# Hand-over of the last attention output tile from ScalarE to VectorE: scaling, high half and low half from PSUM bank VB

A Trainium2 kernel in raw Bass, reviewed for correctness before it was run.

## The reference

~~~python
import numpy as np
import jax
import jax.numpy as jnp
def _softmax(x, axis=-1):
    return jax.nn.softmax(x, axis=axis)
def _gelu(x):
    return jax.nn.gelu(x, approximate=True)
def _silu(x):
    return jax.nn.silu(x)
def _sigmoid(x):
    return jax.nn.sigmoid(x)
def _layernorm(x, axis=-1, eps=1e-05):
    m = jnp.mean(x, axis=axis, keepdims=True)
    v = jnp.var(x, axis=axis, keepdims=True)
    return (x - m) / jnp.sqrt(v + eps)
def _scatter_add(tgt, idx, src, axis=0):
    return tgt.at[idx].add(src)
def _segment_sum(src, seg, n):
    return jax.ops.segment_sum(src, seg, n)
kernel_name = 'mk_sandwich_d1_jaxref_r8_c21502'
def setup_inputs(seed: int=0):
    np.random.seed(seed)
    _w = jnp.asarray
    def _L0_attn_setup():
        import jax, jax.numpy as jnp
        import numpy as np
        Q_DIM = 512
        N_HEADS = 32
        HEAD_DIM = 128
        INNER = N_HEADS * HEAD_DIM
        EPS = 1e-06
        def rms_norm(x, w):
            xf = x.astype(jnp.float32)
            var = jnp.mean(xf * xf, axis=-1, keepdims=True)
            return (w.astype(jnp.float32) * xf * jax.lax.rsqrt(var + EPS)).astype(x.dtype)
        key = jax.random.key(seed)
        ks = jax.random.split(key, 12)
        s = 1.0 / np.sqrt(Q_DIM)
        return {'hidden_states': jax.random.normal(ks[0], (2, 256, Q_DIM), dtype=jnp.float32), 'Wq': jax.random.normal(ks[1], (Q_DIM, INNER), dtype=jnp.float32) * s, 'bq': jnp.zeros((INNER,), dtype=jnp.float32), 'Wk': jax.random.normal(ks[2], (Q_DIM, INNER), dtype=jnp.float32) * s, 'bk': jnp.zeros((INNER,), dtype=jnp.float32), 'Wv': jax.random.normal(ks[3], (Q_DIM, INNER), dtype=jnp.float32) * s, 'bv': jnp.zeros((INNER,), dtype=jnp.float32), 'Wo': jax.random.normal(ks[4], (INNER, Q_DIM), dtype=jnp.float32) * s, 'bo': jnp.zeros((Q_DIM,), dtype=jnp.float32), 'gq': jnp.ones((INNER,), dtype=jnp.float32), 'gk': jnp.ones((INNER,), dtype=jnp.float32)}
    _L0_attn_in = _L0_attn_setup()
    def _L0_ffn_setup():
        import jax, jax.numpy as jnp
        import numpy as np
        MAX_THRESHOLD = 1.0 / 8.0
        SCALING = 32.0 / 16.0
        key = jax.random.key(seed)
        ks = jax.random.split(key, 8)
        B_, S, D, O, E, R = (4, 256, 512, 512, 8, 16)
        sd = 1.0 / np.sqrt(D)
        return {'x': jax.random.normal(ks[0], (B_, S, D), jnp.float32), 'W_base': jax.random.normal(ks[1], (O, D), jnp.float32) * sd, 'b_base': jax.random.normal(ks[2], (O,), jnp.float32) * 0.01, 'W_gate': jax.random.normal(ks[3], (E, D), jnp.float32) * sd, 'W_thr': jax.random.normal(ks[4], (1, D), jnp.float32) * sd, 'b_thr': jax.random.normal(ks[5], (1,), jnp.float32) * 0.01, 'A': jax.random.normal(ks[6], (E, R, D), jnp.float32) * sd, 'B': jax.random.normal(ks[7], (O,), jnp.float32)[None, :, None] * jnp.zeros((E, O, R), jnp.float32) + jax.random.normal(jax.random.fold_in(key, 7), (E, O, R), jnp.float32) * (1.0 / np.sqrt(R))}
    _L0_ffn_in = _L0_ffn_setup()
    _d = {'L0_attn_hidden_states': _L0_attn_in['hidden_states'], 'L0_attn_Wq': _L0_attn_in['Wq'], 'L0_attn_bq': _L0_attn_in['bq'], 'L0_attn_Wk': _L0_attn_in['Wk'], 'L0_attn_bk': _L0_attn_in['bk'], 'L0_attn_Wv': _L0_attn_in['Wv'], 'L0_attn_bv': _L0_attn_in['bv'], 'L0_attn_Wo': _L0_attn_in['Wo'], 'L0_attn_bo': _L0_attn_in['bo'], 'L0_attn_gq': _L0_attn_in['gq'], 'L0_attn_gk': _L0_attn_in['gk'], 'L0_ffn_W_base': _L0_ffn_in['W_base'], 'L0_ffn_b_base': _L0_ffn_in['b_base'], 'L0_ffn_W_gate': _L0_ffn_in['W_gate'], 'L0_ffn_W_thr': _L0_ffn_in['W_thr'], 'L0_ffn_b_thr': _L0_ffn_in['b_thr'], 'L0_ffn_A': _L0_ffn_in['A'], 'L0_ffn_B': _L0_ffn_in['B']}
    _x0 = _d['L0_attn_hidden_states']
    _d['L0_attn_hidden_states'] = jax.random.normal(jax.random.fold_in(jax.random.key(seed), 1), (2, 512, 512), dtype=_x0.dtype)
    del _x0
    return _d
def reference(L0_attn_hidden_states, L0_attn_Wq, L0_attn_bq, L0_attn_Wk, L0_attn_bk, L0_attn_Wv, L0_attn_bv, L0_attn_Wo, L0_attn_bo, L0_attn_gq, L0_attn_gk, L0_ffn_W_base, L0_ffn_b_base, L0_ffn_W_gate, L0_ffn_W_thr, L0_ffn_b_thr, L0_ffn_A, L0_ffn_B):
    def _L0_attn_ref(hidden_states, Wq, bq, Wk, bk, Wv, bv, Wo, bo, gq, gk):
        import jax, jax.numpy as jnp
        import numpy as np
        Q_DIM = 512
        N_HEADS = 32
        HEAD_DIM = 128
        INNER = N_HEADS * HEAD_DIM
        EPS = 1e-06
        def rms_norm(x, w):
            xf = x.astype(jnp.float32)
            var = jnp.mean(xf * xf, axis=-1, keepdims=True)
            return (w.astype(jnp.float32) * xf * jax.lax.rsqrt(var + EPS)).astype(x.dtype)
        B, S, _ = hidden_states.shape
        q = hidden_states @ Wq + bq
        k = hidden_states @ Wk + bk
        v = hidden_states @ Wv + bv
        q = rms_norm(q, gq)
        k = rms_norm(k, gk)
        q = q.reshape(B, S, N_HEADS, HEAD_DIM).transpose(0, 2, 1, 3)
        k = k.reshape(B, S, N_HEADS, HEAD_DIM).transpose(0, 2, 1, 3)
        v = v.reshape(B, S, N_HEADS, HEAD_DIM).transpose(0, 2, 1, 3)
        scale = 1.0 / np.sqrt(HEAD_DIM)
        attn = jnp.einsum('bhqd,bhkd->bhqk', q.astype(jnp.float32), k.astype(jnp.float32)) * scale
        attn = jax.nn.softmax(attn, axis=-1)
        out = jnp.einsum('bhqk,bhkd->bhqd', attn, v.astype(jnp.float32))
        out = out.transpose(0, 2, 1, 3).reshape(B, S, INNER).astype(hidden_states.dtype)
        return out @ Wo + bo
    def _L0_ffn_ref(x, W_base, b_base, W_gate, W_thr, b_thr, A, B):
        import jax, jax.numpy as jnp
        import numpy as np
        MAX_THRESHOLD = 1.0 / 8.0
        SCALING = 32.0 / 16.0
        base = jnp.einsum('bsd,od->bso', x, W_base) + b_base
        D = x.shape[-1]
        xf = x.reshape(-1, D)
        gate_logits = jax.nn.softmax(xf @ W_gate.T, axis=-1)
        thresholds = jax.nn.sigmoid(xf @ W_thr.T + b_thr) * MAX_THRESHOLD
        adapted = gate_logits - thresholds
        selected = (adapted >= 0).astype(x.dtype)
        weights = adapted * selected
        wsum = jnp.sum(weights, axis=-1, keepdims=True)
        wsum = jnp.where(wsum == 0, jnp.ones_like(wsum), wsum)
        weights = weights / wsum
        h = jnp.einsum('nd,erd->ner', xf, A)
        moe = jnp.einsum('ner,ne,eor->no', h, weights, B) * SCALING
        out = base + moe.reshape(base.shape)
        return out
    x = L0_attn_hidden_states
    x = x + _layernorm(_L0_attn_ref(_layernorm(x, axis=-1), L0_attn_Wq, L0_attn_bq, L0_attn_Wk, L0_attn_bk, L0_attn_Wv, L0_attn_bv, L0_attn_Wo, L0_attn_bo, L0_attn_gq, L0_attn_gk), axis=-1)
    x = x + _layernorm(_L0_ffn_ref(_layernorm(x, axis=-1), L0_ffn_W_base, L0_ffn_b_base, L0_ffn_W_gate, L0_ffn_W_thr, L0_ffn_b_thr, L0_ffn_A, L0_ffn_B), axis=-1)
    return x
_drawn_inputs = setup_inputs
def setup_inputs(seed=0):
    import zlib
    import numpy as np
    out = dict(_drawn_inputs(seed))
    spreads = {'L0_attn_bq': (0.0, 0.1),
     'L0_attn_bk': (0.0, 0.8),
     'L0_attn_bv': (0.0, 0.1),
     'L0_attn_bo': (0.0, 0.1),
     'L0_attn_gq': (1.0, 0.2),
     'L0_attn_gk': (1.0, 0.2)}
    factors = {'L0_ffn_b_base': 8.0}
    for name, (base, spread) in spreads.items():
        noise = np.random.default_rng([zlib.crc32(name.encode()), seed]).standard_normal(out[name].shape)
        drawn = base * np.exp(spread * noise) if base else spread * noise
        out[name] = jnp.asarray(drawn.astype(out[name].dtype))
    for name, factor in factors.items():
        out[name] = (out[name] * factor).astype(out[name].dtype)
    return out
~~~

## The kernel before

This version failed with a data race:

~~~text
PsumBankConflict: PSUM bank conflict (core 0): Activation READ(ps) and the earlier DVE READ(ps) both use PSUM bank 6, partitions 0-31, and nothing orders them: the earlier instruction is DVE instruction #1415 and engine Activation is only synchronized with DVE instructions through #1402. Two engines may not access one 2048-byte PSUM bank within the same 32-partition quadrant at the same time, reads included and whether or not their bytes overlap (here partitions 0-127 on DVE and 0-127 on Activation): the bank is one single-ported RAM per partition and the hardware does not arbitrate. On trn2 the NEFF runs to completion and NRT reports TRAINIUM_NC_ERROR_TYPE_PSUM_COLLISION (NRT_EXEC_COMPLETED_WITH_ERR, code 1004), a colliding read can return corrupted data and a colliding Activation or DVE write is mostly dropped; measured for every pairing of a PE write, an Activation read or write and a DVE read or write in one block, clean across quadrants and across banks. Order the two with a semaphore wait, or put them on different banks. (neuron-cc's scheduler fences such pairs, in a pass concourse does not run; Tile serializes the accesses to each PSUM bank.)
[cut]
~~~

Parts that the change does not touch are left out, as marked.

~~~python
from contextlib import ExitStack
import concourse.bass as bass
from concourse import mybir
F32 = mybir.dt.float32
F32R = mybir.dt.float32r
F16 = mybir.dt.float16
ALU = mybir.AluOpType
ACT = mybir.ActivationFunctionType
AX = mybir.AxisListType
P = 128
def build(nc, x, w_qk, w_vo, tables, bo, w_base, w_in, b_t, b_base, b_thr, out):
    NT = x.shape[0]
    D = x.shape[2]
    C = D // P
    HEADS = w_qk.shape[0]
    INNER = HEADS * P
    PAIRS = HEADS // 2
    TB = NT // 2
    S = TB * P
    TOK = NT * P
    E = 8
    R = P // E
    IN = P + E + 1
    WIDE = 2 * P
    LN_EPS, RMS_EPS = 1e-5, 1e-6
    SCORE_SCALE = float(P) ** -0.5
    assert C == TB == 4 and S == 512
    BY_BATCH = [(par, g) for b in range(2) for par in range(2) for g in (2 * b, 2 * b + 1)]
    vo_top_scratch = nc.dram_tensor("vo_top_scratch", [2, P], F32, kind="Internal").ap()
    qk_top_scratch = nc.dram_tensor("qk_top_scratch", [HEADS, P, 2], F32, kind="Internal").ap()
    q_k_scratch = nc.dram_tensor("q_k_scratch", [HEADS, 2, P, 2, S], F32, kind="Internal").ap()
    with ExitStack() as ctx:
        def sb(name, shape, dt=F32, stack=ctx):
            return stack.enter_context(nc.sbuf_tensor(name, shape, dt))
        def sem(name):
            return ctx.enter_context(nc.semaphore(name))
        ps = ctx.enter_context(nc.psum_tensor("ps", [P, 8, 512], F32))
        SCORE, YB, VB, OB = 0, 4, 6, 7
        X_UP, W_UP, QK_UP, P_UP = 2.0 ** 10, 2.0 ** 14, 2.0 ** 9, 2.0 ** 14
        V_DOWN = 2.0 ** 15 / (D * W_UP * X_UP)
        Q_DOWN = 2.0 ** 14 / (D * W_UP * X_UP)
        O_DOWN = 0.5 / P_UP
        B_UP = W_UP * X_UP * V_DOWN * 0.5 / W_UP
        LEAST = 1e-20
        X = (0, 1, 2, 3, 2, 3, 6, 7)
        SUMS = (5, 5, 7, 1)
        Z = ((4, 5, 6, 7), (7, 2, 3, 6))
        HIDDEN = (2, 0)
        BASE = ((0, 1, 4, 5), (4, 5, 6, 7))
        HW = (6, 2)
# ... lines 51 to 286 left out
        def _(sp):
# ... lines 288 to 292 left out
            load_wa(0, 0)
            sp.dma_start(tab[:, :, :], tables).then_inc(tab_loaded, 16)
            load_wa(1, 1)
            for t in range(TB, NT):
# ... lines 297 to 381 left out
            def step(p, s, first=False, weights=True, more=True):
# ... lines 383 to 396 left out
                if not (first and s < 2):
                    sp.wait_ge(o_product, n - 1)
                    sp.sem_inc(turn_begun, 1)
                sp.dma_start_transpose(pair_k[:, s % 2, 0].rearrange("p i k q -> p (i k) q"),
# ... lines 401 to 438 left out
        def _(pool):
# ... lines 440 to 461 left out
            def phase_a(i, first=False):
                for par in range(2):
# ... lines 464 to 473 left out
                    for w in range(2):
                        pool.wait_ge(sq_ready, 5 + 2 * par + w if first else 4 * h + 3 + w)
                        pool.tensor_tensor(acc[:, w, :], acc[:, w, :], squares[:, par, w, :],
                                           ALU.add).then_inc(acc_ready, 1)
            def split_weights(hi_ready, lo_ready, count, lo, stage, hi, up, done):
                pool.wait_ge(hi_ready, count)
# ... lines 480 to 493 left out
            def add_squares(pos):
# ... lines 495 to 498 left out
                pool.tensor_tensor(acc[:, w, cols], acc[:, w, cols], squares[:, par, w, cols],
                                   ALU.add).then_inc(acc_ready, 1)
            def rms_roots(b):
                cols = slice(NT * b, NT * b + NT)
# ... lines 503 to 528 left out
            def split_o(s, n):
# ... lines 530 to 532 left out
                pool.sem_inc(o_begun, 1)
                pool.tensor_copy(oth[:, sl, cols], o_t[:, sl, :]).then_inc(oth_ready, 1)
                pool.wait_ge(oth_ready, n + 1)
                pool.tensor_tensor(otl[:, sl, cols], o_t[:, sl, :], oth[:, sl, cols],
                                   ALU.subtract).then_inc(otl_ready, 1)
            def step(p, s, par, prepare=True, weights=True):
                n = 4 * p + s
# ... lines 540 to 589 left out
            def add_ffn(t):
                pool.wait_ge(ffn_normed, t + 1)
                pool.tensor_tensor(y[:, t, :], y[:, t, :], x_again(t), ALU.add).then_inc(out_ready[0], 1)
            ln_roots(1, 0, TB)
            ln_roots(2, 0, TB)
# ... lines 595 to 605 left out
        def _(act):
            def high_wa(h, slot):
                act.wait_ge(qk_up_ready, h + 1)
                for w in range(2):
                    act.activation(wa_hi[:, slot, w], wa_stage[:, slot, w], ACT.Copy,
                                   scale=qk_up[:, slot, w:w + 1]).then_inc(wa_hi_ready, 1)
            def norm_x(*tiles):
                for t in tiles:
                    act.wait_ge(nmr_ready, t // 2 + 1)
                    act.activation(y[:, t, :], y[:, t, :], ACT.Identity, bias=nmr[:, 0, t:t + 1],
                                   scale=rstd[:, 0, t:t + 1]).then_inc(x_normed[0], 1)
            def high_x(b):
                for t in range(TB * b, TB * b + TB):
                    act.wait_ge(x_turned, t + 1)
                    act.activation(xh[:, :, t * P:(t + 1) * P],
                                   ps[:, X[t], :].rearrange("p (c n) -> p c n", c=C), ACT.Copy,
                                   scale=X_UP).then_inc(xh_ready, 1)
            norm_x(0)
            norm_x(2)
# ... lines 625 to 631 left out
            def bias_columns(h, par):
                act.activation(q_k_bias[:, par, :], tab[:, 0:2, bass.ds(h, 1)].rearrange(
                    "p w a -> p (w a)"), ACT.Copy, scale=X_UP).then_inc(bias_ready, 1)
            def square(par, g, slot, count):
                w, b = g % 2, g // 2
                act.wait_ge(qk_product, count)
                act.activation(squares[:, par, w, b * S:(b + 1) * S], ps[:, 4 * par + g, :],
                               ACT.Square, bias=q_k_bias[:, par, w:w + 1],
                               scale=qk_down[:, slot, w:w + 1]).then_inc(sq_ready, 1)
            def query(par, g, slot):
                b = g // 2
                act.activation(q_s[:, par, b * S:(b + 1) * S], ps[:, 4 * par + g, :], ACT.Identity,
                               bias=q_b[:, slot:slot + 1], scale=Q_DOWN).then_inc(q_s_ready, 1)
                act.activation(pair(qk_out[:, par, b, 1, :])[:, 0, :], ps[:, 4 * par + g, :], ACT.Identity,
                               bias=q_b[:, slot:slot + 1], scale=Q_DOWN).then_inc(q_hi_ready, 1)
            def item(par, g, slot, count):
                square(par, g, slot, count)
# ... lines 649 to 675 left out
            def split_wv(pair, slot, c):
                act.activation(wv_hi[:, slot, c:c + 2, :], wv_stage[:, c:c + 2, :],
                               ACT.Copy, scale=v_up[:, :]).then_inc(wv_hi_ready, 1)
            def split_wo(pair, slot, h):
                act.activation(wo_hi[:, slot, h, :], wo_stage[:, h, :], ACT.Copy,
                               scale=o_up[:, :]).then_inc(wo_hi_ready, 1)
            with act.Fori(1, PAIRS // 2 - 1) as i:
                for o in range(-2, 2):
                    phase_a(i, o)
            for o in range(-2, 2):
                phase_a(PAIRS // 2 - 1, o)
            act.wait_ge(v_up_ready, 1)
            split_wv(0, 0, 0)
            split_wv(0, 0, 2)
            for pos, (par, g) in enumerate(BY_BATCH[0:6]):
                if pos == 0 or pos == 2:
                    act.wait_ge(acc_ready, 2 * HEADS - 2 + pos)
                    act.wait_ge(q_b_ready, HEADS - 1 + par)
                    bias_columns(HEADS - 2 + par, par)
                    act.wait_ge(bias_ready, HEADS - 1 + par)
                if pos % 2 == 0:
                    act.wait_ge(stored[par][g // 2], 16 * (PAIRS - 1))
                item(par, g, 2 + par, 8 * (PAIRS - 1) + pos + 1)
                if pos == 3:
                    act.wait_ge(wv_loaded, 32)
                    split_wv(1, 1, 0)
                    split_wv(1, 1, 2)
            act.wait_ge(stored[1][1], 16 * (PAIRS - 1))
            square(*BY_BATCH[6], 3, 8 * PAIRS - 1)
            def evacuate_v(item, tile, bank):
                act.wait_ge(v_product, item)
                act.activation(vh[:, tile:tile + 2, :], ps[:, bank, :].rearrange("p (t n) -> p t n", t=2),
                               ACT.Copy, scale=V_DOWN).then_inc(vh_ready, 1)
            def high_k(s, m):
                act.wait_ge(qk_scaled, m + 1)
                act.activation(k_hi[:, s % 2, :], qk_in[:, s, 0, :], ACT.Copy).then_inc(qk_hi_ready, 1)
            def spread(b, bank):
                act.wait_ge(rms_spread, b + 1)
                act.activation(factors(b), ps[:, bank, :], ACT.Copy, scale=QK_UP).then_inc(rms_row_ready, 1)
            spread(0, 4)
            query(*BY_BATCH[6], 3)
            square(*BY_BATCH[7], 3, 8 * PAIRS)
            high_k(0, 0)
            evacuate_v(1, 0, VB)
            high_k(1, 1)
            act.wait_ge(o_up_ready, 1)
            split_wo(0, 0, 0)
            split_wo(0, 0, 1)
            def evacuate_o(h, s, n):
                act.wait_ge(o_product, n + 1)
                act.sem_inc(o_begun, 1)
                act.activation(o_t[:, s % 2, :], ps[:, OB, :], ACT.Identity, bias=tab[:, 4, bass.ds(h, 1)],
                               scale=O_DOWN).then_inc(o_t_ready, 1)
            def last_high():
                act.wait_ge(o_product, 4 * PAIRS)
                act.activation(oth[:, 1, S:2 * S], ps[:, VB, :], ACT.Identity, bias=tab[:, 4, HEADS - 1:HEADS],
                               scale=O_DOWN).then_inc(last_high_ready, 1)
            def exponentials(n, sl, i):
                act.wait_ge(max_ready, 4 * n + i + 1)
                act.activation(ps[:, SCORE + i, :], ps[:, SCORE + i, :], ACT.Exp, bias=neg_max[:, sl, i:i + 1],
                               scale=-1.0, accum_out=row_sum[:, sl, i:i + 1]).then_inc(exp_ready, 1)
            def high_halves(n, sl, i, first=False):
                if i == 0:
                    act.wait_ge(inv_ready, n + 1)
                    if not first:
                        act.wait_ge(high_turned, 16 * n)
                act.activation(pair_q[:, 0, i, :], ps[:, SCORE + i, :], ACT.Identity,
                               scale=row_inv[:, sl, i:i + 1]).then_inc(high_ready, 1)
            def output(p, s):
                evacuate_o(2 * p + s % 2 - (0 if s >= 2 else 2), (s - 2) % 4, 4 * p + s - 2)
            def step(p, s, par, weights, value=True, prepare=True):
                n = 4 * p + s
                sl = s % 2
                output(p, s)
                for i in range(TB):
                    exponentials(n, sl, i)
                if prepare:
                    high_k((s + 2) % 4, n + 2)
                for i in range(TB):
                    high_halves(n, sl, i)
                if value:
                    evacuate_v(n + 2, 2 * ((s + 1) % 4), VB)
                weights()
            def first_steps():
                for i in range(TB):
                    exponentials(0, 0, i)
                for i in range(TB):
                    high_halves(0, 0, i, True)
                spread(1, YB)
                evacuate_v(2, 2, OB)
                for i in range(TB):
                    exponentials(1, 1, i)
                high_k(2, 2)
                for i in range(TB):
                    high_halves(1, 1, i)
                high_k(3, 3)
                evacuate_v(3, 4, VB)
                for i in range(TB):
                    exponentials(2, 0, i)
                output(0, 2)
                high_k(0, 4)
                for i in range(TB):
# ... lines 778 to 808 left out
            def high_base(*chunks):
                def some():
                    act.wait_ge(wb_loaded, 16 * C)
                    for c in chunks:
                        act.activation(wb_hi[:, c, :], wb_stage[:, c, :], ACT.Copy).then_inc(ffn_hi_ready, 1)
                return some
            def high_others():
                act.wait_ge(bt_loaded, 16)
                act.activation(bt_hi[:, :], bt_stage, ACT.Copy).then_inc(ffn_hi_ready, 1)
                act.wait_ge(in_loaded, 16)
                act.activation(in_hi, in_stage, ACT.Copy).then_inc(ffn_hi_ready, 1)
            step(PAIRS - 1, 0, 1, high_base(0, 1))
            step(PAIRS - 1, 1, 1, high_base(2, 3))
            step(PAIRS - 1, 2, 1, high_others, prepare=False)
            def norm_y(b):
                act.wait_ge(nmr_ready, 5 + 2 * b)
                for t in range(TB * b, TB * b + TB):
                    act.activation(y[:, t, :], y[:, t, :], ACT.Identity, bias=nmr[:, 1, t:t + 1],
                                   scale=rstd[:, 1, t:t + 1]).then_inc(y_normed, 1)
            def make_z(b):
                act.wait_ge(nmr_ready, 6 + 2 * b)
                for k in range(0, TB, 2):
                    t = TB * b + k
                    if b:
                        act.wait_ge(z_turned, k + 1)
                    act.activation(z[:, k, :], y[:, t, :], ACT.Identity, bias=nmr[:, 2, t:t + 1],
                                   scale=rstd[:, 2, t:t + 1]).then_inc(z_ready[0], 1)
            def high_z(b, tiles):
                for t in (TB * b + k for k in tiles):
                    act.wait_ge(z_turned, t + 1)
                    act.activation(zh[:, :, t * P:(t + 1) * P],
                                   ps[:, Z[b][t % TB], :].rearrange("p (c n) -> p c n", c=C),
                                   ACT.Copy).then_inc(zh_ready, 1)
            def gate_exps(b):
                gb = slice(TB * b, TB * b + TB)
                act.wait_ge(gate_in, 2 * b + 1)
                act.activation(g_e[:, gb, :], g_e[:, gb, :], ACT.Exp).then_inc(gate_exp, 1)
                act.wait_ge(gate_in, 2 * b + 2)
                act.activation(g_s[:, 1, gb], g_s[:, 0, gb], ACT.Exp, scale=-1.0).then_inc(gate_exp, 1)
            def high_hw(b):
                act.wait_ge(hw_turned, b + 1)
                act.activation(hw_hi[:, b, :], ps[:, HW[b], :], ACT.Copy).then_inc(hw_hi_ready, 1)
            def norm_ffn(t, count):
                act.wait_ge(nmr_ready, count)
                act.activation(x_again(t), x_again(t), ACT.Identity, bias=nmr[:, 3, t:t + 1],
                               scale=rstd[:, 3, t:t + 1]).then_inc(ffn_normed, 1)
            LAST = 4 * PAIRS - 1
            step(PAIRS - 1, 3, 1, nothing, value=False, prepare=False)
# ... lines 857 to 873 left out
        def _(pe):
# ... lines 875 to 883 left out
            def turn_tables():
                pe.wait_ge(gain_step, 1)
                pe.transpose(ps[0:HEADS, 6, 0:P], tab[:, 3, :], ident[:, :])
                pe.transpose(ps[0:HEADS, 6, P:2 * P], tab[:, 0, :], ident[:, :]).then_inc(gain_turned, 1)
            def spread_tops():
                pe.wait_ge(gain_step, 4)
# ... lines 890 to 976 left out
            pe.wait_ge(wv_lo_ready, 2)
            v_item(0, 0, VB)
            pe.wait_ge(k_out_ready, 2 * HEADS - 1)
            pe.wait_ge(var_ready, 5)
            def y_item(slot, tile, bank):
                cols = slice(tile * P, (tile + 1) * P)
                for h in range(2):
                    ins = three(ps[:, bank, :], (oth[:, h, cols], otl[:, h, cols]),
                                (wo_hi[:, slot, h, :], wo_lo[:, slot, h, :]), h == 0, h == 1)
                ins.then_inc(y_product, 1)
# ... lines 987 to 995 left out
            def attend(n, sl, b, bank=OB):
# ... lines 997 to 999 left out
                for k in range(TB):
                    ins = three(ps[:, bank, :], (vh[:, TB * b + k, d], vl[:, TB * b + k, d]),
                                (pair_k[:, sl, 0, :, k, :], pair_k[:, sl, 1, :, k, :]), k == 0, k == TB - 1)
                ins.then_inc(o_product, 1)
            def rows(p, s, par, n, wait=True):
                pair, slot = (p, par) if s == 3 else (p - 1, 1 - par)
                pe.wait_ge(otl_ready, n - 1)
                pe.wait_ge(wo_lo_ready, 2 * pair + 2)
                for k in range(2):
# ... lines 1009 to 1037 left out
            attend(0, 0, 0)
            pe.wait_ge(otl_ready, 1)
            attend(1, 1, 0)
            pe.wait_ge(qk_lo_ready, 4)
# ... lines 1042 to 1058 left out
            N = 4 * PAIRS - 2
            pe.wait_ge(qk_lo_ready, N + 1)
            scores(N, 2)
            values(PAIRS - 1, 2, 1, N)
            pe.wait_ge(otl_ready, N - 1)
            attend(N - 1, 1, 0)
            pe.wait_ge(qk_lo_ready, N + 2)
# ... lines 1066 to 1068 left out
            y_item(0, 7, YB + 1)
            pe.wait_ge(otl_ready, N)
            pe.wait_ge(wo_lo_ready, 2 * PAIRS)
            pe.wait_ge(vl_ready, N + 2)
# ... lines 1073 to 1081 left out
            def last_rows(h):
                for t in range(TB):
# ... lines 1084 to 1086 left out
                    if h == 1:
                        ins.then_inc(y_product, 1)
            pe.wait_ge(otl_ready, N + 1)
            pe.wait_ge(y_added, 2 * N)
            last_rows(0)
# ... lines 1092 to 1149 left out
        def _(dve):
# ... lines 1151 to 1171 left out
            def variances(stage, t, k):
                tiles = slice(t, t + k)
                dve.wait_ge(mv_ready, measured[0])
                dve.tensor_scalar(var_eps[:, stage, tiles], mv[:, stage, tiles, 1], LN_EPS, None,
                                  ALU.add).then_inc(var_ready, 1)
            def wait_roots():
                roots[0] += 1
# ... lines 1179 to 1201 left out
            def query_bias(h, par):
                dve.wait_ge(qk_up_ready, h + 1)
                dve.sem_inc(col_begun, 1)
                dve.tensor_scalar(q_b[:, par:par + 1], tab[:, 0, bass.ds(h, 1)], qk_up[:, par, 0:1], X_UP * Q_DOWN,
                                  ALU.mult, ALU.mult).then_inc(q_b_ready, 1)
            def key_columns(h, par):
                dve.tensor_scalar(k_b[:, par:par + 1], tab[:, 1, bass.ds(h, 1)], qk_up[:, par, 1:2], X_UP,
                                  ALU.mult, ALU.mult).then_inc(k_cols_ready, 1)
                dve.tensor_scalar(k_g[:, par:par + 1], tab[:, 3, bass.ds(h, 1)], qk_down[:, par, 1:2], None,
                                  ALU.mult).then_inc(k_cols_ready, 1)
                dve.tensor_scalar(exp_scale[:, bass.ds(h, 1)], exp_scale[:, bass.ds(h, 1)], qk_down[:, par, 0:1],
# ... lines 1213 to 1243 left out
            def gain_products():
                dve.wait_ge(tab_loaded, 16)
                dve.tensor_tensor(tab[:, 3, :], tab[:, 2, :], tab[:, 3, :], ALU.mult).then_inc(gain_step, 1)
            def gain_tops():
                dve.wait_ge(gain_turned, 1)
# ... lines 1249 to 1264 left out
            def scale_tables():
                dve.wait_ge(exp_scale_ready, 3)
                dve.reciprocal(gain_up[:, :], gain_down[:, :]).then_inc(gain_step, 1)
                dve.tensor_reduce(vo_top[:, 0:1], tab[:, 4, :], AX.X, ALU.max,
                                  apply_absolute_value=True).then_inc(gain_step, 1)
                dve.wait_ge(gain_step, 6)
                dve.tensor_tensor(tab[:, 3, :], tab[:, 3, :], gain_up[:, :], ALU.mult).then_inc(gain_step, 1)
                dve.tensor_scalar(vo_top[:, 0:1], vo_top[:, 0:1], 1.0 / D, None, ALU.mult).then_inc(u_top_ready, 1)
                dve.wait_ge(gain_step, 7)
# ... lines 1274 to 1330 left out
            def store_k(par, b, slot, count):
                dve.wait_ge(sq_ready, count)
                dve.tensor_scalar(qk_out[:, par, b, 0, :], ps[:, 4 * par + 2 * b + 1, :],
                                  k_b[:, slot:slot + 1], k_g[:, slot:slot + 1],
                                  ALU.add, ALU.mult).then_inc(k_out_ready, 1)
            def largest_of_unit(u, slot, count):
                dve.wait_ge(u_loaded[slot], count)
# ... lines 1338 to 1368 left out
            def value_biases():
                dve.tensor_scalar(tab[:, 4, :], tab[:, 4, :], v_up[:, :], B_UP,
                                  ALU.mult, ALU.mult).then_inc(v_bias_ready, 1)
            def largest_out():
# ... lines 1373 to 1409 left out
            def mean_squares(b, bank):
                cols = slice(NT * b, NT * b + NT)
                dve.wait_ge(col_sums, b + 1)
                dve.tensor_scalar(sq_eps[:, cols], ps[:, bank, cols], 1.0 / (INNER * X_UP * X_UP), RMS_EPS,
                                  ALU.mult, ALU.add).then_inc(var_ready, 1)
            def scores_down(n, h, sl, b):
                dve.tensor_scalar(score_down[:, sl, :], rms[:, NT * b:NT * b + TB + 1], exp_scale[:, bass.ds(h, 1)],
                                  None, ALU.mult).then_inc(score_down_ready, 1)
            def low_wv(pair, c):
                dve.wait_ge(wv_hi_ready, 2 * pair + c // 2 + 1)
                dve.scalar_tensor_tensor(out=wv_lo[:, pair, c:c + 2, :], in0=wv_stage[:, c:c + 2, :], scalar=v_up[:, :],
                                         in1=wv_hi[:, pair, c:c + 2, :], op0=ALU.mult,
                                         op1=ALU.subtract).then_inc(wv_lo_ready, 1)
            def low_wo(h):
                dve.wait_ge(wo_hi_ready, h + 1)
                dve.scalar_tensor_tensor(out=wo_lo[:, 0, h, :], in0=wo_stage[:, h, :], scalar=o_up[:, :],
                                         in1=wo_hi[:, 0, h, :], op0=ALU.mult,
                                         op1=ALU.subtract).then_inc(wo_lo_ready, 1)
            largest_out()
            low_wv(0, 0)
            low_wv(0, 2)
            dve.wait_ge(stored[0][0], 16 * (PAIRS - 1))
            dve.wait_ge(k_cols_ready, 3 * HEADS)
            store_k(0, 0, 2, 8 * PAIRS - 6)
            dve.wait_ge(stored[1][0], 16 * (PAIRS - 1))
            store_k(1, 0, 3, 8 * PAIRS - 4)
            mean_squares(0, 0)
            low_wv(1, 0)
            low_wv(1, 2)
            dve.wait_ge(stored[0][1], 16 * (PAIRS - 1))
            store_k(0, 1, 2, 8 * PAIRS - 2)
            out_factors()
            dve.wait_ge(rms_ready, 1)
            scores_down(0, 0, 0, 0)
            dve.wait_ge(stored[1][1], 16 * (PAIRS - 1))
            store_k(1, 1, 3, 8 * PAIRS)
            def split_v(item, tile, bank):
                dve.wait_ge(vh_ready, item)
                dve.scalar_tensor_tensor(out=vl[:, tile:tile + 2, :],
                                         in0=ps[:, bank, :].rearrange("p (t n) -> p t n", t=2),
                                         scalar=V_DOWN, in1=vh[:, tile:tile + 2, :], op0=ALU.mult,
                                         op1=ALU.subtract).then_inc(vl_ready, 1)
            split_v(1, 0, VB)
            low_wo(0)
            low_wo(1)
            def add_y(count, tile, bank, to=None):
                dve.wait_ge(y_product, count)
                to = tile if to is None else to
                return dve.scalar_tensor_tensor(out=y[:, tile, :], in0=ps[:, bank, :], scalar=y_down[:, :],
                                                in1=y[:, to, :], op0=ALU.mult, op1=ALU.add)
            def last_scale():
                dve.wait_ge(otl_ready, 4 * PAIRS - 2)
                dve.wait_ge(o_product, 4 * PAIRS)
                dve.tensor_scalar(o_t[:, 1, :], ps[:, VB, :], O_DOWN, tab[:, 4, HEADS - 1:HEADS],
                                  ALU.mult, ALU.add).then_inc(last_scaled, 1)
            def last_low():
                dve.wait_ge(last_high_ready, 1)
                dve.wait_ge(last_scaled, 1)
                dve.tensor_tensor(otl[:, 1, S:2 * S], o_t[:, 1, :], oth[:, 1, S:2 * S],
                                  ALU.subtract).then_inc(last_low_ready, 1)
            def maxima(n, sl):
                dve.wait_ge(score_down_ready, n + 1)
                dve.sem_inc(col_begun, 1)
                for i in range(TB):
                    dve.wait_ge(scores_ready, 4 * n + i + 1)
                    dve.tensor_scalar(ps[:, SCORE + i, :], ps[:, SCORE + i, :], score_down[:, sl, i:i + 1], None,
                                      ALU.mult, ALU.min, accum_out=neg_max[:, sl, i:i + 1]).then_inc(max_ready, 1)
            def inverses(n, sl):
                dve.wait_ge(exp_ready, 4 * n + 4)
                dve.reciprocal(row_rec[:, sl, :], row_sum[:, sl, :]).then_inc(rec_ready, 1)
                dve.wait_ge(rec_ready, n + 1)
                dve.tensor_scalar(row_inv[:, sl, :], row_rec[:, sl, :], P_UP, None,
                                  ALU.mult).then_inc(inv_ready, 1)
            def low_halves(n, sl, i, first=False):
                dve.wait_ge(high_ready, 4 * n + i + 1)
                if i == 0 and not first:
                    dve.wait_ge(low_turned, 16 * n)
                dve.scalar_tensor_tensor(out=pair_q[:, 1, i, :], in0=ps[:, SCORE + i, :],
                                         scalar=row_inv[:, sl, i:i + 1],
                                         in1=pair_q[:, 0, i, :], op0=ALU.mult,
                                         op1=ALU.subtract).then_inc(low_ready, 1)
            def add_rows(s, n, to=None):
                for k in range(2):
                    add_y(2 * n - 5 + k, 2 * ((s + 1) % 4) + k, YB + k, to).then_inc(y_added, 1)
            def step(p, s, par, first=False, value=True, rows=True, down=True, bank=VB, to=None):
                n = 4 * p + s
                sl = s % 2
                maxima(n, sl)
                if first:
                    mean_squares(1, YB + 1)
                if rows:
                    add_rows((s - 1) % 4, n - 1, to)
                inverses(n, sl)
                for i in range(TB):
                    low_halves(n, sl, i, first)
                if value:
                    split_v(n + 2, 2 * ((s + 1) % 4), bank)
                if down:
                    if first:
                        dve.wait_ge(rms_ready, 2)
                    scores_down(n + 1, 2 * p + (s + 1) % 2 + (2 if s == 3 else 0), 1 - sl, (s + 1) % 4 // 2)
            for s in range(4):
                step(0, s, 0, first=s == 0, rows=False, bank=(OB, VB, YB + 1, VB)[s])
            dve.wait_ge(y_down_ready, 1)
            dve.wait_ge(y_set, 16)
# ... lines 1515 to 1525 left out
            def add_x(t):
# ... lines 1527 to 1529 left out
                else:
                    dve.wait_ge(x_reloaded, 16 * TB)
                link(dve.tensor_tensor(y[:, t, :], y[:, t, :], x_again(t), ALU.add))
            def make_z(b):
                for k in range(1, TB, 2):
# ... lines 1535 to 1549 left out
            def gate_arguments(b):
# ... lines 1551 to 1557 left out
                dve.tensor_scalar(g_s[:, 0, gb], both(b)[:, :, P + E], thr_bias[:, 0:1], None,
                                  ALU.add).then_inc(gate_in, 1)
            def gates(b):
                gb = slice(TB * b, TB * b + TB)
                dve.wait_ge(gate_exp, 2 * b + 2)
                dve.tensor_scalar(g_s[:, 5, gb], g_s[:, 1, gb], 8.0, 8.0, ALU.mult, ALU.add)
                link(dve.tensor_reduce(g_s[:, 3, gb], g_e[:, gb, :], AX.X, ALU.add))
                dve.reciprocal(g_s[:, 6, gb], g_s[:, 5, gb])
                link(dve.reciprocal(g_s[:, 4, gb], g_s[:, 3, gb]))
                link(dve.tensor_tensor(g_p[:, gb, :], g_e[:, gb, :], over_experts(b, 4), ALU.mult))
                link(dve.tensor_tensor(g_w[:, gb, :], g_p[:, gb, :], over_experts(b, 6), ALU.subtract))
                link(dve.tensor_scalar(g_p[:, gb, :], g_w[:, gb, :], 0.0, 2.0, ALU.max, ALU.mult))
                link(dve.tensor_reduce(g_s[:, 7, gb], g_p[:, gb, :], AX.X, ALU.add))
                link(dve.tensor_scalar(g_s[:, 8, gb], g_s[:, 7, gb], 0.0, None, ALU.is_equal))
                link(dve.scalar_tensor_tensor(out=g_s[:, 9, gb], in0=g_s[:, 7, gb], scalar=0.5,
                                              in1=g_s[:, 8, gb], op0=ALU.mult, op1=ALU.add))
                link(dve.reciprocal(g_s[:, 7, gb], g_s[:, 9, gb]))
                link(dve.tensor_tensor(g_w[:, gb, :], g_p[:, gb, :], over_experts(b, 7), ALU.mult))
                dve.tensor_tensor(hw[:, b, :].rearrange("p (t e r) -> p t e r", e=E, r=R),
                                  both(b)[:, :, 0:P].rearrange("p t (e r) -> p t e r", r=R),
                                  g_w[:, gb, :].unsqueeze(3).broadcast_to([P, TB, E, R]),
                                  ALU.mult).then_inc(hw_ready, 1)
            def low_hw(b):
                dve.wait_ge(hw_hi_ready, b + 1)
                dve.tensor_tensor(hw_lo[:, b, :], ps[:, HW[b], :], f32(hw_hi[:, b, :]),
                                  ALU.subtract).then_inc(hw_lo_ready, 1)
            def add_bias(t):
                dve.wait_ge(ffn_product, t + 1)
                return dve.tensor_tensor(x_again(t), ps[:, BASE[t // TB][t % TB], :], bb, ALU.add)
            def add_ffn(t):
                dve.wait_ge(ffn_normed, t + 1)
                dve.tensor_tensor(y[:, t, :], y[:, t, :], x_again(t), ALU.add).then_inc(out_ready[1], 1)
            N = 4 * PAIRS - 2
            step(PAIRS - 1, 2, 1)
            maxima(N + 1, 1)
            added = 2 * N - 6
            add_y(added + 1, 6, YB).then_inc(y_added, 1)
            inverses(N + 1, 1)
            add_y(added + 2, 7, YB + 1).then_inc(y_added, 1)
            for i in range(TB):
                low_halves(N + 1, 1, i)
            added += 2
            for t, bank in enumerate((VB, YB, YB + 1, SCORE)):
                add_y(added + t + 1, t, bank).then_inc(y_added, 1)
                if t:
                    dve.wait_ge(y_added, added + t)
                    tile_stats(y_tile, 1, t - 1)
            added += TB
            dve.wait_ge(y_added, added)
            tile_stats(y_tile, 1, TB - 1)
            for t in range(TB):
                tile_moments(1, t)
            variances(1, 0, TB)
            last_scale()
            offsets(1, 0, TB)
            last_low()
            moments(y_tile, 2, range(TB), before=add_x)
            variances(2, 0, TB)
            for t in range(TB, TB + 2):
                add_y(added + t - TB + 1, t, SCORE + t - TB).then_inc(y_added, 1)
            offsets(2, 0, TB)
            make_z(0)
            for t in range(TB + 2, NT):
                add_y(added + t - TB + 1, t, SCORE + t - TB).then_inc(y_added, 1)
            dve.wait_ge(y_added, added + TB)
            moments(y_tile, 1, range(TB, NT), before=lambda t: low_z(t - TB, 0))
            variances(1, TB, TB)
            offsets(1, TB, TB)
            gate_arguments(0)
            moments(y_tile, 2, range(TB, NT), before=add_x)
            variances(2, TB, TB)
            gates(0)
            offsets(2, TB, TB)
            make_z(1)
            low_hw(0)
            for k in range(3):
                low_z(k, 1)
            dve.wait_ge(bb_loaded, 16)
            for t in range(TB):
                add_bias(t).then_inc(ffn_read, 1)
            low_z(3, 1)
            dve.wait_ge(ffn_read, TB)
            moments(x_again, 3, range(TB))
            variances(3, 0, TB)
            offsets(3, 0, TB)
            gate_arguments(1)
            gates(1)
            add_ffn(1)
            add_ffn(3)
            low_hw(1)
            for t in range(TB, NT):
                link(add_bias(t))
                moments(x_again, 3, (t,))
                variances(3, t, 1)
                if t > TB:
                    offsets(3, t - 1, 1)
            t = NT - 1
            link(dve.tensor_scalar(x_again(t), x_again(t), mv[:, 3, t, 0:1], None, ALU.subtract))
            add_ffn(TB + 1)
            wait_roots()
            dve.scalar_tensor_tensor(out=y[:, t, :], in0=x_again(t), scalar=rstd[:, 3, t:t + 1],
                                     in1=y[:, t, :], op0=ALU.mult, op1=ALU.add).then_inc(out_ready[1], 1)
def kernel(L0_attn_hidden_states, L0_attn_Wq, L0_attn_bq, L0_attn_Wk, L0_attn_bk, L0_attn_Wv, L0_attn_bv,
           L0_attn_Wo, L0_attn_bo, L0_attn_gq, L0_attn_gk, L0_ffn_W_base, L0_ffn_b_base, L0_ffn_W_gate,
# ... lines 1662 to 1666 left out
    D, C = x.shape[-1], x.shape[-1] // P
# ... lines 1668 to 1697 left out
    aps = [nc.dram_tensor(name, a.shape, mybir.dt.from_np(a.dtype), kind="ExternalInput").ap()
           for name, a in arrays.items()]
    out = nc.dram_tensor("out", arrays["x"].shape, F32, kind="ExternalOutput").ap()
# ... lines 1701 to 1704 left out
~~~

## The change

The last attention product sits in PSUM bank 6 (`VB`) and has to be split into a high half `oth` and a low half `otl` for the final output projection. ScalarE now applies the scale and the bias once, in place in PSUM, and then copies the result into the high half. VectorE subtracts that high half from the same PSUM bank to get the low half. The separate VectorE pass into `o_t` goes away, so the two engines take turns on the bank instead of reading it together.

~~~diff
--- before.py
+++ after.py
@@ -727,10 +727,12 @@
                 act.activation(o_t[:, s % 2, :], ps[:, OB, :], ACT.Identity, bias=tab[:, 4, bass.ds(h, 1)],
                                scale=O_DOWN).then_inc(o_t_ready, 1)
             def last_high():
                 act.wait_ge(o_product, 4 * PAIRS)
-                act.activation(oth[:, 1, S:2 * S], ps[:, VB, :], ACT.Identity, bias=tab[:, 4, HEADS - 1:HEADS],
-                               scale=O_DOWN).then_inc(last_high_ready, 1)
+                act.activation(ps[:, VB, :], ps[:, VB, :], ACT.Identity, bias=tab[:, 4, HEADS - 1:HEADS],
+                               scale=O_DOWN).then_inc(last_scaled, 1)
+                act.wait_ge(last_scaled, 1)
+                act.activation(oth[:, 1, S:2 * S], ps[:, VB, :], ACT.Copy).then_inc(last_high_ready, 1)
             def exponentials(n, sl, i):
                 act.wait_ge(max_ready, 4 * n + i + 1)
                 act.activation(ps[:, SCORE + i, :], ps[:, SCORE + i, :], ACT.Exp, bias=neg_max[:, sl, i:i + 1],
                                scale=-1.0, accum_out=row_sum[:, sl, i:i + 1]).then_inc(exp_ready, 1)
@@ -1456,17 +1458,11 @@
                 dve.wait_ge(y_product, count)
                 to = tile if to is None else to
                 return dve.scalar_tensor_tensor(out=y[:, tile, :], in0=ps[:, bank, :], scalar=y_down[:, :],
                                                 in1=y[:, to, :], op0=ALU.mult, op1=ALU.add)
-            def last_scale():
-                dve.wait_ge(otl_ready, 4 * PAIRS - 2)
-                dve.wait_ge(o_product, 4 * PAIRS)
-                dve.tensor_scalar(o_t[:, 1, :], ps[:, VB, :], O_DOWN, tab[:, 4, HEADS - 1:HEADS],
-                                  ALU.mult, ALU.add).then_inc(last_scaled, 1)
             def last_low():
                 dve.wait_ge(last_high_ready, 1)
-                dve.wait_ge(last_scaled, 1)
-                dve.tensor_tensor(otl[:, 1, S:2 * S], o_t[:, 1, :], oth[:, 1, S:2 * S],
+                dve.tensor_tensor(otl[:, 1, S:2 * S], ps[:, VB, :], oth[:, 1, S:2 * S],
                                   ALU.subtract).then_inc(last_low_ready, 1)
             def maxima(n, sl):
                 dve.wait_ge(score_down_ready, n + 1)
                 dve.sem_inc(col_begun, 1)
@@ -1607,9 +1603,8 @@
             tile_stats(y_tile, 1, TB - 1)
             for t in range(TB):
                 tile_moments(1, t)
             variances(1, 0, TB)
-            last_scale()
             offsets(1, 0, TB)
             last_low()
             moments(y_tile, 2, range(TB), before=add_x)
             variances(2, 0, TB)
~~~

## The check

The check is the build for the chip, then a run in the instruction-level simulator with its race detector on. The run must end, and the outputs must be finite and agree with the reference within bounds. The ways it can end:

A. it passes
B. a data race: two accesses to the same memory (SBUF, PSUM or DRAM) that nothing orders, a PSUM bank conflict among them
C. a semaphore race: a wait that different increments can meet, or an increment or clear that is not ordered with a wait and can change what the wait sees
D. deadlock or hang: instructions wait on each other for ever, whether the build finds the cycle, the simulator stops, or the run times out
E. NaN or inf turns up in an output or on the way
F. wrong values: finite, but they differ from the reference by more than the check allows
G. a read of memory that was never written or still holds another tile's data, or an access out of bounds
H. the build refuses the kernel: no space, an operand or instruction that the hardware rules do not allow, or a check of the builder such as low-precision accumulation
I. the chip stops the program with an error

## The review, before the run

**Bank 6 between ScalarE and VectorE (the old fault).** ScalarE now does both the in-place scale and the copy into `oth`. VectorE touches the bank only in `last_low`, after `dve.wait_ge(last_high_ready, 1)`. That increment sits on the copy, the last ScalarE instruction on the bank. `last_scale`, the conflicting reader, is gone together with its only visible call. The skill's PSUM page forbids two engines on one bank and quadrant even for reads, and the semaphore now separates them.

**Bank 6, earlier users.** The new write comes after `act.wait_ge(o_product, 4 * PAIRS)`, so the final matmul of the product has completed. VectorE's previous read of the bank is the first `add_y` of the tuple `(VB, YB, YB + 1, SCORE)`.
- The old report says Activation was synchronized with DVE through #1402, 13 instructions before #1415.
- If waits count, counting back from `last_scale` reaches the fourth `add_y`. If they do not, it reaches the first. This takes each stats or moments helper as one instruction.
- Either way the VB read is covered. The added write on ScalarE therefore meets no unordered reader.

**Bank 6, later users.** `Z[0] = (4, 5, 6, 7)` makes PE write bank 6 again with the turned z.
- Tile 2 of z is made by ScalarE after `nmr_ready` reaches 6, which comes from `offsets(2, 0, TB)`.
- That call follows `last_low` and two `add_y` calls in VectorE's order.
- Those `add_y` calls need `y_product` from `last_rows(1)`, which reads the `otl` that `last_low` writes.
- So the overwrite follows the last read. `HW[0]` and `Z[1]` use bank 6 later still.

**Read after write inside ScalarE.** The copy reads what the in-place activation wrote. `act.wait_ge(last_scaled, 1)` lies between them, and the increment is on the producing instruction.

**Semaphore counts.** `last_scaled` has one visible increment, now from ScalarE, and one wait for 1. `last_high_ready` has one increment and one wait for 1. ScalarE waits on its own already issued instruction, so no cycle appears. VectorE needed ScalarE's `last_high` before too, so the cross-engine wait graph only loses edges.

**Removed waits.** The wait on `otl_ready` for `4 * PAIRS - 2` (62 with 16 pairs) protected `o_t[:, 1, :]` from being overwritten while Pool read it. `last_low` and `last_high` no longer touch `o_t`, so nothing needs it. The wait on `o_product` now reaches VectorE through `last_high_ready`. Only `offsets(1, 0, TB)` can start earlier, and it works on statistics after its roots.

**`oth[:, 1, S:2 * S]` and `otl[:, 1, S:2 * S]`.** The earlier content belongs to item 59. Pool wrote it and PE's projection for the pair before consumed it, in PE order before the final product. `o_product` carries that order to ScalarE, and `last_high_ready` carries it to VectorE.

**Operand rules.** `last_low` has one PSUM input and one SBUF input, within the limit of one PSUM tensor that the PSUM page gives for VectorE. `low_hw` has the same form. The PSUM write is fp32. In-place activation on PSUM already occurs in `exponentials`. All operands start at partition 0 and one output is exactly one 512-column fp32 bank.

**Numerics.** The result is still `O_DOWN * ps + bias`. It is stored as fp32 and then rounded into `oth`. The subtraction uses the very value that was rounded, so high plus low rebuilds it. Before, two engines each computed the affine.

**Written bits.** A ScalarE write does not change them. The next visible use of the bank is the turned z, which does not accumulate on this content.

**Least trusted place.** The kernel's tail after this point: the earlier run stopped here, so the z, gate and FFN bank rotation was not exercised by it. Much of the PE and Pool code there is not shown. What is visible is consistent: `nmr_ready` counts 5 to 8, `y_added` reaching 2N = 124 and then 128, and `low_z(3, 1)` placed late for bank reuse.

A 86%, B 6%, C 1%, D 3%, E 0.5%, F 2%, G 0.5%, H 0.5%, I 0.5%.

Forecast: A.

## The result

The version passed the check. It also gave the right result on a Trainium2 chip.

## Why

The earlier run decides what was wrong. It reported `Activation READ(ps) and the earlier DVE READ(ps)` on PSUM bank 6, with ScalarE synchronized only "through #1402" while the VectorE read was #1415. The version before had two readers of bank 6 behind the same matmul count. ScalarE read it in `last_high`, and VectorE read it in `last_scale` with `dve.tensor_scalar(o_t[:, 1, :], ps[:, VB, :], ...)`. Both waited for `o_product` at `4 * PAIRS`, and neither waited for the other.

**The two engines now take turns.** `last_scale` is gone. ScalarE scales the bank in place and copies it into `oth`, and the copy carries `.then_inc(last_high_ready, 1)`. In this hand-over VectorE reads the bank only after `dve.wait_ge(last_high_ready, 1)` in `last_low`. If that increment sat on the first activation instead, VectorE could read the bank while ScalarE was still copying, which is the earlier conflict again (not run).

**The copy reads what ScalarE has just written.** `act.wait_ge(last_scaled, 1)` stands between the two activations, and the producing activation raises that semaphore. One semaphore serves VectorE: `last_high_ready` implies that the scaling has landed too. Without the wait, program order alone would separate a write and a read of one bank (not run).

**The new write comes after VectorE's earlier read.** The remaining VectorE reader just before is `add_y` on `VB`. Take `tile_stats` and `tile_moments` as one instruction each and do not count waits. From that `add_y` to `last_scale` there are then three more `add_y`, four statistics, four moments, one `variances` and `last_scale` itself. That is thirteen, the exact distance from #1402 to #1415. ScalarE was thus already ordered after that read, and the change leaves `act.wait_ge(o_product, 4 * PAIRS)` as it was. The helper bodies are left out, so the count supports the reading without proving it. The pass confirms the ordering itself.

**The removed wait was not needed.** `last_scale` also waited for `otl_ready` at `4 * PAIRS - 2`, which kept VectorE from overwriting `o_t[:, 1, :]` under Pool. No instruction of the new hand-over touches `o_t`. PE has `pe.wait_ge(otl_ready, N)` with `N = 4 * PAIRS - 2`, the same count, ahead of its last stretch. If the final `attend` lies in the left-out lines after that wait, `o_product` and then `last_high_ready` carry it to VectorE.

**Later use of the bank.** `Z[0]` uses bank 6 again. ScalarE's part of that z needs `nmr_ready` at 6, and `offsets(2, 0, TB)` follows `last_low` in VectorE's code. The `add_y` calls between them need the last projection, which has to use `otl` (most of the body of `last_rows` is left out).

**Numerics.** VectorE subtracts `oth` from the same fp32 bank that was rounded into `oth`, so the two halves rebuild one stored value up to the rounding of the low half. Subtracting before the in-place scaling, or from an unscaled bank, would give a wrong low half (not run).

The evidence does not settle which of these waits the schedule leans on, since no run left one out. It also does not show the left-out PE and Pool lines on which part of the later bank order rests.

## On a chip

A simulator pass by itself leaves open whether the real bank sees overlapping accesses: the skill's PSUM page says that the hardware does not arbitrate, ends with an error status, and can return wrong data even without the error near the edge of the overlap. Here the version also gave the right result on a Trainium2 chip, as the result states; timing on the chip is not shown.

## The review in hindsight

The forecast was right. The deciding step was "VectorE touches the bank only in `last_low`, after `dve.wait_ge(last_high_ready, 1)`", together with placing the increment on the last ScalarE instruction that uses the bank in this hand-over. The review also used the numbers in the old report to check the new in-place write against the earlier `add_y` on `VB`, and said what it assumed about the helpers.

One step could have quoted more. The review says that the removed wait on `otl_ready` "protected `o_t[:, 1, :]`", and rests the reuse of `otl` on the PE's order, carried on by `o_product` and `last_high_ready`. The printed `pe.wait_ge(otl_ready, N)` carries the same count, 62, and could be quoted for Pool's earlier write of `otl`, if the final `attend` comes after it; PE's own earlier reads still rest on the PE's order.

Its least trusted place, the tail that it took the earlier run not to have exercised, was a fair choice. The pass covers it.

## What to carry to other kernels

When two engines need the same PSUM bank, look for a wait by one that covers the other's last access, even if both only read; a common wait on the producing matmul orders neither against the other. When a fix moves work from one engine to another, check that the semaphore sits on the last instruction that uses the bank or on a later compute instruction of that engine, that a write and a later read on the same engine have a wait or an explicit drain between them, and that each wait removed is either no longer needed or still carried by another chain. The instruction numbers in a conflict report can be counted back through the code to see which earlier accesses are already ordered.
